# A change to a kernel

A Trainium2 kernel in Tile for eight cores. Each change is traced through the code before it is run; then its result is given, and at the end why.

## The inputs

From the reference program:

~~~python
kernel_name = 'mk_adaln_d1_jaxref_r4_de4731'
~~~

The reference program's inputs, by name, type and shape, before any split over the cores:

~~~text
L0_attn_x: bfloat16 [4, 1024, 512]
L0_attn_qn_g: bfloat16 [512]
L0_attn_qn_b: bfloat16 [512]
L0_attn_kvn_g: bfloat16 [512]
L0_attn_kvn_b: bfloat16 [512]
L0_attn_Wq: bfloat16 [512, 512]
L0_attn_bq: bfloat16 [512]
L0_attn_Wkv: bfloat16 [512, 1024]
L0_attn_bkv: bfloat16 [1024]
L0_attn_Wo: bfloat16 [512, 512]
L0_attn_bo: bfloat16 [512]
L0_attn_ln_g: bfloat16 [32]
L0_attn_ln_b: bfloat16 [32]
L0_ffn_w_gate: bfloat16 [2048, 512]
L0_ffn_w_up: bfloat16 [2048, 512]
L0_ffn_w_down: bfloat16 [512, 2048]
L0_c: bfloat16 [4, 512]
L0_wmod: bfloat16 [512, 3072]
~~~

## The kernel

This version passes the check below.

~~~python
from contextlib import ExitStack
import numpy as np
import ml_dtypes
import concourse.bass as bass
from concourse import mybir
from concourse.libnrt import (
    TRN2_NUM_CORES_PER_NODE,
    PhysicalAddress,
    get_dma_mask_from_physical,
    logical_to_physical_core_id,
)
from concourse.kernels.custom_comms.operand import DstId, remote_transfer
BF = mybir.dt.bfloat16
F32 = mybir.dt.float32
I32 = mybir.dt.int32
ALU = mybir.AluOpType
AF = mybir.ActivationFunctionType
ET = mybir.EngineType
ALL = [list(range(8))]
NODE = TRN2_NUM_CORES_PER_NODE
SHIFT = 36.0
GOOD = 8 * 8192 - 0.5
SCALE = 32.0 ** -0.5
def input_shard_spec():
    b = ("core_a", "core_b")
    e = ("core_a", "core_b", "hbm")
    return {
        "L0_attn_x": (b, None, None),
        "L0_ffn_w_gate": (e, None),
        "L0_ffn_w_up": (e, None),
        "L0_ffn_w_down": (None, e),
    }
def _tables():
    bf = ml_dtypes.bfloat16
    f = np.float32
    ident = np.eye(128, dtype=f)
    blk = np.kron(np.eye(4, dtype=f), np.ones((32, 32), f))
    cen = ident - blk / 32.0
    rot = np.zeros((128, 128), f)
    for i in range(64):
        rot[2 * i, 2 * i + 1] = -1.0
        rot[2 * i + 1, 2 * i] = 1.0
    cr = cen @ rot
    sel = np.kron(np.eye(4, dtype=f), np.ones((32, 1), f))
    selb = np.zeros((128, 512), f)
    for h in range(64):
        selb[h, 32 * (h % 16):32 * (h % 16) + 32] = 1.0
    consts = np.concatenate([ident, cen.T, cr.T, sel, selb], axis=1).astype(bf)
    freq = (np.arange(0, 32, 2, dtype=f) / f(32)) * np.log(f(30000.0)).astype(f)
    trig, mask = [], []
    for p in range(2):
        pos = (2 * np.arange(512) + p).astype(f)
        ang = (pos[:, None] * freq[None, :]).astype(f).astype(np.float64)
        ang = np.tile(np.repeat(ang, 2, axis=1), (1, 4)).T
        k = np.arange(128)[:, None]
        q = np.arange(128)[None, :]
        own = (k <= q).astype(f)
        oth = (k <= q).astype(f) if p == 1 else (k < q).astype(f)
        trig.append(np.concatenate([np.cos(ang), np.sin(ang)], axis=1))
        mask.append(np.concatenate([own, oth], axis=1))
    core = np.zeros((8, 4, 132), f)
    for r in range(8):
        core[r, r // 2, 0:128] = 1.0
        core[r, :, 128] = 0.25 if r in (0, 1, 6, 7) else 0.0
        core[r, :, 129] = 1.0 if r in (4, 5) else 0.0
    return consts, np.concatenate(trig, axis=0).astype(f), np.concatenate(mask, axis=0).astype(bf), core.reshape(32, 132)
def _phys(arm, rank):
    me = arm.logical
    return logical_to_physical_core_id(me - me % 8 + rank, arm.node_id_4, trn_type="TRN2")
def _send(cc, arm, rank, sem, src, dst):
    pd = _phys(arm, rank)
    mask = get_dma_mask_from_physical(arm.pa.phys, pd)
    pa = PhysicalAddress.from_phys(pd)
    cc.remote_dma_fused([remote_transfer(
        dst_ids=[DstId(rid=pa.rid, pnc=pa.pnc)], dma_engine_mask=mask,
        remote_sem=sem.sem, src=src, dst=dst)])
def _nmask(arm, src_rank, dst_rank):
    return bin(get_dma_mask_from_physical(_phys(arm, src_rank), _phys(arm, dst_rank))).count("1")
def kernel(tc, ins, outs):
    nc = tc.nc
    I = {k[3:]: v[:] for k, v in ins.items()}
    PE, V, S, G, SY = nc.tensor, nc.vector, nc.scalar, nc.gpsimd, nc.sync
    consts_np, trig_np, mask_np, core_np = _tables()
    d_const = nc.inline_tensor(consts_np, name="tab_const")
    d_trig = nc.inline_tensor(trig_np, name="tab_trig")
    d_mask = nc.inline_tensor(mask_np, name="tab_mask")
    d_core = nc.inline_tensor(core_np, name="tab_core")
    pid = nc.sync.partition_id()
    par = pid % 2
    PSUM = bass.MemoryType.PSUM
    with ExitStack() as es:
        pool = es.enter_context(tc.sbuf_pool(name="sb", bufs=1))
        wk = es.enter_context(tc.sbuf_pool(name="wk", bufs=2))
        psa = es.enter_context(tc.tile_pool(name="psa", bufs=3, space=PSUM))
        psv = es.enter_context(tc.tile_pool(name="psv", bufs=1, space=PSUM))
        pss = es.enter_context(tc.tile_pool(name="pss", bufs=2, space=PSUM))
        def sb(name, shape, dt=BF):
            return pool.tile(shape, dt, name=name)
        def pA(shape=(128, 512), dt=F32):
            return psa.tile(list(shape), dt, name="pa", tag="pa")
        def pS(shape=(128, 2, 512), dt=F32):
            return pss.tile(list(shape), dt, name="ps", tag="ps")
        x_sb = sb("x_sb", [128, 4, 512])
        rows = sb("rows", [40, 128])
        cst = sb("cst", [128, 900])
        trig = sb("trig", [128, 2, 512], F32)
        mtab = sb("mtab", [128, 2, 128])
        wm = sb("wm", [128, 4, 1024])
        wms = sb("wms", [128, 4, 256])
        core = sb("core", [4, 132], F32)
        wq = sb("wq", [128, 4, 512])
        wkk = sb("wkk", [128, 4, 512])
        wv = sb("wv", [128, 4, 512])
        wo = sb("wo", [128, 4, 512])
        wgu = sb("wgu", [128, 2, 2, 512])
        wg, wu = wgu[:, 0], wgu[:, 1]
        wd = sb("wd", [128, 4, 256])
        brow = sb("brow", [1, 1024])
        mine = sb("mine", [128, 3072])
        ev = [sb(f"ev{i}", [128, 8, 1024]) for i in range(3)]
        KV = 4 * 256 + 2 * 528
        kv = [sb(f"kv{f}", [128, KV]) for f in range(2)]
        kvr = [sb(f"kvr{f}", [128, KV]) for f in range(2)]
        fl_s = sb("fl_s", [1, 16], F32)
        fl_r = sb("fl_r", [1, 8, 16], F32)
        mm_s = sb("mm_s", [4, 2, 256])
        mm_r = sb("mm_r", [4, 8, 2, 256])
        ys = nc.dram_tensor("ys_gather", [4, 4, 128, 2, 512], BF, kind="Internal")
        ys2 = nc.dram_tensor("ys_again", [4, 4, 128, 2, 512], BF, kind="Internal")
        cc = es.enter_context(tc.collective(
            replica_groups=ALL, shared_outs=[*[e[:] for e in ev], *[k[:] for k in kvr], mm_r[:], fl_r[:], ys[:], ys2[:]], sems=12))
        with tc.manual_schedule(engines={ET.PE, ET.Activation, ET.DVE, ET.SP}):
            def v4(ap):
                return ap.rearrange("(k p) -> k p", p=128)
            G.dma_start(out=rows[0:16, :], in_=I["c"].rearrange("b (k p) -> (b k) p", p=128))
            SY.dma_start(out=cst[:], in_=d_const[:, :])
            wmv = I["wmod"].rearrange("(k p) n -> p k n", p=128)
            SY.dma_start(out=wm[:, :, 512:1024], in_=wmv[:, :, 512:1024])
            SY.dma_start(out=core[:], in_=d_core[bass.ds(pid * 4, 4), :])
            SY.dma_start(out=x_sb[:], in_=I["attn_x"][0].rearrange("(j p two) d -> p j (two d)", j=4, two=2)[:, :, bass.ds(par * 512, 512)])
            SY.dma_start(out=wm[:, :, 0:512], in_=wmv[:, :, 0:512])
            wkvv = I["attn_Wkv"].rearrange("(k p) n -> p k n", p=128)
            for i, n in enumerate(["attn_qn_g", "attn_qn_b", "attn_kvn_g", "attn_kvn_b", "attn_bq"]):
                G.dma_start(out=rows[16 + 4 * i:20 + 4 * i, :], in_=v4(I[n]))
            G.dma_start(out=rows[36:40, :], in_=v4(I["attn_bkv"][0:512]))
            lnrow = sb("lnrow", [2, 128])
            for i, n in enumerate(["attn_ln_g", "attn_ln_b"]):
                G.dma_start(out=lnrow[i:i + 1, :].rearrange("o (a d) -> o a d", a=4), in_=I[n].unsqueeze(0).unsqueeze(0).to_broadcast([1, 4, 32]))
            SY.dma_start(out=wg, in_=I["ffn_w_gate"].rearrange("(h p) d -> p h d", p=128))
            SY.dma_start(out=wu, in_=I["ffn_w_up"].rearrange("(h p) d -> p h d", p=128))
            SY.dma_start(out=wkk[:], in_=wkvv[:, :, 0:512])
            SY.dma_start(out=wd[:], in_=I["ffn_w_down"].rearrange("(k p) n -> p k n", p=128))
            SY.dma_start(out=wq[:], in_=I["attn_Wq"].rearrange("(k p) n -> p k n", p=128))
            SY.dma_start(out=trig[:], in_=d_trig[bass.ds(par * 128, 128), :].rearrange("p (c t) -> p c t", c=2))
            SY.dma_start(out=wv[:], in_=wkvv[:, :, 512:1024])
            SY.dma_start(out=wms[:], in_=wmv[:, :, bass.ds(pid * 256 + 1024, 256)])
            SY.dma_start(out=mtab[:], in_=d_mask[bass.ds(par * 128, 128), :].rearrange("p (c t) -> p c t", c=2))
            G.dma_start(out=brow[:, 0:512], in_=I["attn_bkv"][512:1024].unsqueeze(0))
            G.dma_start(out=brow[:, 512:1024], in_=I["attn_bo"].unsqueeze(0))
            SY.dma_start(out=wo[:], in_=I["attn_Wo"].rearrange("(k p) n -> p k n", p=128))
            ident = cst[:, 0:128]
            cenT = cst[:, 128:256]
            crT = cst[:, 256:384]
            sel = cst[:, 384:388]
            selb = cst[0:64, 388:900]
            ones_r = sb("ones_r", [1, 128])
            V.memset(ones_r[:], 1.0)
            for f in range(2):
                V.memset(kv[f][:, 1024:KV].rearrange("p (j h e) -> p j h e", j=2, h=16)[:, :, :, 32:33], 1.0)
            st1 = sb("st1", [128, 4, 2], F32)
            st2 = sb("st2", [128, 4, 2], F32)
            h_sb = sb("h_sb", [128, 4, 512])
            hnT = sb("hnT", [128, 4, 512])
            ca1 = sb("ca1", [128, 512])
            sa = sb("sa", [128, 512])
            c16 = sb("c16", [128, 16], F32)
            s_hi = sb("s_hi", [128, 4, 4])
            s_lo = sb("s_lo", [128, 4, 4])
            sbb = sb("sbb", [128, 4, 128])
            onehot = sb("onehot", [4, 128])
            nshift = sb("nshift", [128, 1], F32)
            V.memset(nshift[:], -SHIFT)
            ones_c = sb("ones_c", [128, 1], F32)
            V.memset(ones_c[:], 1.0)
            ones_cb = sb("ones_cb", [128, 1])
            V.memset(ones_cb[:], 1.0)
            V.memset(fl_s[:], 0.0)
            def stats(j, src, st):
                bs = wk.tile([128, 6], F32, name="bs")
                V.bn_stats(out=bs[:], in_=src[:, j, :])
                V.bn_aggr(out=st[:, j, :], in_=bs[:])
            def rsq_steps(v, y, t, it=2):
                V.tensor_scalar(out=t[:].bitcast(I32), in0=v.bitcast(I32), scalar1=1, scalar2=None, op0=ALU.logical_shift_right)
                yield
                V.tensor_scalar(out=y[:].bitcast(I32), in0=t[:].bitcast(I32), scalar1=-1.0, scalar2=float(0x5F3759DF), op0=ALU.mult, op1=ALU.add)
                yield
                for _ in range(it):
                    V.tensor_tensor(out=t[:], in0=y[:], in1=y[:], op=ALU.mult)
                    yield
                    V.scalar_tensor_tensor(out=t[:], in0=t[:], scalar=-0.5, in1=v, op0=ALU.mult, op1=ALU.mult)
                    yield
                    V.scalar_tensor_tensor(out=y[:], in0=t[:], scalar=1.5, in1=y[:], op0=ALU.add, op1=ALU.mult)
                    yield
            def run(*gens):
                gens = list(gens)
                while gens:
                    for g in list(gens):
                        try:
                            next(g)
                        except StopIteration:
                            gens.remove(g)
            def chain(*gens):
                for g in gens:
                    yield from g
            def rstd4(st, nm):
                v = wk.tile([128, 4], F32, name="rsv")
                y, t = sb("rs_y" + nm, [128, 4], F32), sb("rs_t" + nm, [128, 4], F32)
                V.tensor_scalar(out=v[:], in0=st[:, :, 1], scalar1=1e-5, scalar2=0.0, op0=ALU.add, op1=ALU.add)
                return y, rsq_steps(v[:], y, t)
            pc = pA((128, 16), BF)
            PE.transpose(pc[:], rows[0:16, :], ident[0:16, 0:16])
            pob = pA((128, 4), F32)
            ohc = sb("ohc", [128, 4], F32)
            V.tensor_copy(out=c16[:], in_=pc[:])
            th = sb("th", [128, 16], F32)
            S.activation(out=th[:], in_=c16[:], func=AF.Tanh, scale=0.5)
            V.tensor_copy(out=onehot[:], in_=core[:, 0:128])
            PE.matmul(pob[:], lhsT=onehot[:], rhs=ident[0:4, 0:4], start=True, stop=True)
            sl = sb("sl", [128, 16], F32)
            sown = sb("sown", [128, 4, 4], F32)
            sown1 = sb("sown1", [128, 4], F32)
            shv = s_hi[:].rearrange("p k b -> p b k")
            V.scalar_tensor_tensor(out=sl[:], in0=th[:], scalar=1.0, in1=c16[:], op0=ALU.add, op1=ALU.mult)
            V.tensor_copy(out=ohc[:], in_=pob[:])
            V.tensor_scalar(out=shv, in0=sl[:].rearrange("p (b k) -> p b k", b=4), scalar1=0.5, scalar2=0.0, op0=ALU.mult, op1=ALU.add)
            stats(0, x_sb, st1)
            V.tensor_tensor(out=sown[:], in0=s_hi[:], in1=ohc[:].unsqueeze(1).to_broadcast([128, 4, 4]), op=ALU.mult)
            V.reduce_sum(out=sown1[:], in_=sown[:], axis=mybir.AxisListType.X)
            V.tensor_copy(out=sbb[:], in_=sown1[:].unsqueeze(2).to_broadcast([128, 4, 128]))
            for j in range(1, 4):
                stats(j, x_sb, st1)
            r1, g1 = rstd4(st1, "a")
            run(g1)
            V.scalar_tensor_tensor(out=s_lo[:].rearrange("p k b -> p b k"), in0=sl[:].rearrange("p (b k) -> p b k", b=4), scalar=0.5, in1=shv, op0=ALU.mult, op1=ALU.subtract)
            for m, dst in ((1, ca1), (0, sa)):
                p = pA()
                for k in range(4):
                    PE.matmul(p[:], lhsT=sbb[:, k, :], rhs=wm[:, k, 512 * m:512 * m + 512], start=k == 0, stop=k == 3)
                if m == 1:
                    S.add(out=dst[:], in_=p[:], add=1.0)
                else:
                    S.copy(out=dst[:], in_=p[:])
            for j in (3, 0, 1, 2):
                V.tensor_scalar(out=h_sb[:, j], in0=x_sb[:, j], scalar1=st1[:, j, 0:1], scalar2=r1[:, j:j + 1], op0=ALU.subtract, op1=ALU.mult)
            G.tensor_tensor(out=h_sb[:, 3], in0=h_sb[:, 3], in1=ca1[:], op=ALU.mult)
            G.tensor_tensor(out=h_sb[:, 3], in0=h_sb[:, 3], in1=sa[:], op=ALU.add)
            colt = sb("colt", [128, 26], F32)
            pc = pA((128, 48), BF)
            PE.transpose(pc[:, 0:40], rows[0:40, :], ident[0:40, 0:40])
            PE.transpose(pc[:, 40:42], lnrow[:], ident[0:2, 0:2])
            V.tensor_copy(out=colt[:], in_=pc[:, 16:42])
            qg, qb, kg, kb = (colt[:, 4 * i:4 * i + 4] for i in range(4))
            lng, lnb = colt[:, 24:25], colt[:, 25:26]
            qkb = sb("qkb", [128, 2, 4])
            V.tensor_copy(out=qkb[:, 0], in_=qb)
            V.tensor_copy(out=qkb[:, 1], in_=kb)
            for h in range(2):
                pt = pA((128, 1024), BF)
                for n, w in enumerate((wg, wu)):
                    for k in range(4):
                        PE.transpose(pt[:, n * 512 + k * 128:n * 512 + k * 128 + 128], w[:, h, 128 * k:128 * k + 128], ident)
                S.copy(out=mine[:, 1024 * h:1024 * h + 1024], in_=pt[:])
            for j in range(4):
                if j < 3:
                    V.tensor_tensor(out=h_sb[:, j], in0=h_sb[:, j], in1=ca1[:], op=ALU.mult)
                    V.tensor_tensor(out=h_sb[:, j], in0=h_sb[:, j], in1=sa[:], op=ALU.add)
                stats(j, h_sb, st2)
            waits = []
            pt = pA((128, 1024), BF)
            for h in range(2):
                for k in range(4):
                    PE.transpose(pt[:, h * 512 + k * 128:h * 512 + k * 128 + 128], wd[:, k, 128 * h:128 * h + 128], ident)
            S.mul(out=mine[:, 2048:3072], in_=pt[:], mul=0.5)
            for i in range(3):
                n = cc.remote_dma_broadcast_einops(ev[i][:], mine[:, 1024 * i:1024 * i + 1024], remote_sem=cc.sems[7 + i], repeat="R p f -> S p R f")
                waits.append((cc.sems[7 + i], n, ev[i][:]))
            pb = pA((128, 8), F32)
            bqk = sb("bqk", [128, 8], F32)
            for g in range(4):
                for k in range(4):
                    PE.matmul(pb[:, 4 + g:5 + g], lhsT=wkk[:, k, 128 * g:128 * g + 128], rhs=qkb[:, 1, k:k + 1], start=k == 0, stop=k == 3)
            for k in range(4):
                G.tensor_scalar(out=wkk[:, k], in0=wkk[:, k], scalar1=kg[:, k:k + 1], scalar2=0.0, op0=ALU.mult, op1=ALU.add)
            for g in range(4):
                for k in range(4):
                    PE.matmul(pb[:, g:g + 1], lhsT=wq[:, k, 128 * g:128 * g + 128], rhs=qkb[:, 0, k:k + 1], start=k == 0, stop=k == 3)
            for k in range(4):
                G.tensor_scalar(out=wq[:, k], in0=wq[:, k], scalar1=qg[:, k:k + 1], scalar2=0.0, op0=ALU.mult, op1=ALU.add)
            bv2 = sb("bv2", [1, 512])
            def v_prep():
                pv = pA((1, 512), F32)
                for k in range(4):
                    PE.matmul(pv[:], lhsT=qkb[:, 1, k:k + 1], rhs=wv[:, k, :], start=k == 0, stop=False)
                PE.matmul(pv[:], lhsT=ones_r[:, 0:1], rhs=brow[:, 0:512], start=False, stop=True)
                S.copy(out=bv2[:], in_=pv[:])
                for k in range(4):
                    G.tensor_scalar(out=wv[:, k], in0=wv[:, k], scalar1=kg[:, k:k + 1], scalar2=0.0, op0=ALU.mult, op1=ALU.add)
            v_prep()
            if True:
                pm = pA((4, 256), F32)
                for i in range(8):
                    PE.matmul(pm[:], lhsT=(s_hi if i < 4 else s_lo)[:, i % 4, :], rhs=wms[:, i % 4, :], start=i == 0, stop=i == 7)
                m0 = wk.tile([4, 256], F32, name="xh")
                m1 = wk.tile([4, 256], F32, name="xh")
                m2 = wk.tile([4, 256], F32, name="m2", bufs=1)
                S.copy(out=m0[:], in_=pm[:])
            r2, g2_ = rstd4(st2, "b")
            run(g2_)
            for j in range(4):
                hn = wk.tile([128, 512], BF, name="hn")
                V.tensor_scalar(out=hn[:], in0=h_sb[:, j], scalar1=st2[:, j, 0:1], scalar2=r2[:, j:j + 1], op0=ALU.subtract, op1=ALU.mult)
                pt = pA((128, 4, 128), BF)
                for k in range(4):
                    PE.transpose(pt[:, k, :], hn[:, 128 * k:128 * k + 128], ident)
                S.copy(out=hnT[:, :, 128 * j:128 * j + 128], in_=pt[:])
            V.tensor_tensor(out=bqk[:], in0=pb[:], in1=colt[:, 16:24], op=ALU.add)
            ep = sb("ep", [128, 4], F32)
            V.tensor_tensor(out=ep[:], in0=st2[:, :, 0], in1=st2[:, :, 0], op=ALU.mult)
            V.tensor_tensor(out=ep[:], in0=ep[:], in1=st2[:, :, 1], op=ALU.add)
            V.tensor_scalar(out=ep[:], in0=ep[:], scalar1=1e-20, scalar2=512.0 * SCALE / 1e-5, op0=ALU.max, op1=ALU.mult)
            V.reciprocal(out=ep[:], in_=ep[:])
            def mod_dve():
                V.tensor_scalar(out=m1[:], in0=m0[:], scalar1=0.0, scalar2=2.0, op0=ALU.is_ge, op1=ALU.mult)
                V.scalar_tensor_tensor(out=m2[:], in0=m0[:], scalar=-1.0, in1=m0[:], op0=ALU.mult, op1=ALU.max)
                V.tensor_scalar(out=m2[:], in0=m2[:], scalar1=core[:, 128:129], scalar2=0.0, op0=ALU.max, op1=ALU.add)
                V.tensor_scalar(out=m1[:], in0=m1[:], scalar1=-1.0, scalar2=0.0, op0=ALU.add, op1=ALU.add)
                V.tensor_tensor(out=m0[:], in0=m1[:], in1=m2[:], op=ALU.mult)
                V.tensor_scalar(out=m0[:], in0=m0[:], scalar1=core[:, 129:130], scalar2=0.0, op0=ALU.add, op1=ALU.add)
                V.tensor_copy(out=mm_s[:, 0], in_=m0[:])
                V.tensor_tensor(out=mm_s[:, 1], in0=m0[:], in1=mm_s[:, 0], op=ALU.subtract)
                n0 = cc.remote_dma_broadcast_einops(mm_r[:].rearrange("p r c n -> p r (c n)"), mm_s[:].rearrange("p c n -> p (c n)"), remote_sem=cc.sems[0], repeat="R p f -> S p R f")
                waits.append((cc.sems[0], n0, mm_r[:]))
                yield
            run(mod_dve())
            qT = sb("qT", [128, 4, 512])
            kTv = [kv[f][:, 0:1024].rearrange("p (g t) -> p g t", g=4) for f in range(2)]
            vAv = [kv[f][:, 1024:KV].rearrange("p (j h e) -> p j h e", j=2, h=16) for f in range(2)]
            kTr = [kvr[f][:, 0:1024].rearrange("p (g t) -> p g t", g=4) for f in range(2)]
            vAr = [kvr[f][:, 1024:KV].rearrange("p (j h e) -> p j h e", j=2, h=16) for f in range(2)]
            Q = {}
            def proj(w, f):
                wt, off = (wkk, 4) if w == "k" else (wq, 0)
                t0 = 256 * f
                t1 = wk.tile([128, 4, 256], BF, name="t1")
                t2 = wk.tile([128, 4, 256], BF, name="t2")
                tr = [trig[:, c, t0:t0 + 256].unsqueeze(1).to_broadcast([128, 2, 256]) for c in range(2)]
                for gp in range(2):
                    pa = pA((128, 2, 256))
                    A = wk.tile([128, 2, 256], F32, name="Aqk", bufs=3)
                    for g in (2 * gp, 2 * gp + 1):
                        for k in range(4):
                            PE.matmul(pa[:, g % 2], lhsT=wt[:, k, 128 * g:128 * g + 128], rhs=hnT[:, k, t0:t0 + 256], start=k == 0, stop=k == 3)
                    for g in (2 * gp, 2 * gp + 1):
                        S.activation(out=A[:, g % 2], in_=pa[:, g % 2], func=AF.Identity, bias=bqk[:, off + g:off + g + 1])
                    G.tensor_tensor(out=t2[:, 2 * gp:2 * gp + 2], in0=A[:], in1=tr[1], op=ALU.mult)
                    V.tensor_tensor(out=t1[:, 2 * gp:2 * gp + 2], in0=A[:], in1=tr[0], op=ALU.mult)
                Q[w, f] = (t1, t2)
                yield
            def rot(w, f):
                t1, t2 = Q[w, f]
                pr = pS((128, 4, 256))
                if f == 0:
                    rc = wk.tile([128, 4, 256], F32, name="rc" + w, bufs=1)
                elif w == "k":
                    rc = wgu[:].rearrange("p a b d -> p (a b d)").bitcast(F32).rearrange("p (g t) -> p g t", g=4)
                else:
                    rc = wkk[:].rearrange("p a d -> p (a d)").bitcast(F32).rearrange("p (g t) -> p g t", g=4)
                sq = wk.tile([128, 4, 256], BF, name="sq" + w, bufs=1)
                for gp in range(2):
                    PE.matmul(pr[:, 2 * gp:2 * gp + 2], lhsT=cenT, rhs=t1[:, 2 * gp:2 * gp + 2], start=True, stop=False)
                    PE.matmul(pr[:, 2 * gp:2 * gp + 2], lhsT=crT, rhs=t2[:, 2 * gp:2 * gp + 2], start=False, stop=True)
                S.activation(out=sq[:], in_=pr[:], func=AF.Square)
                S.copy(out=rc[:], in_=pr[:])
                Q[w, f] = (rc, sq)
                yield
            def var(f):
                pq = pA((128, 2, 2, 16))
                vv = wk.tile([128, 2, 2, 16], F32, name="vv", bufs=1)
                for i, w in enumerate("kq"):
                    rc, sq = Q[w, f]
                    for j in range(2):
                        for g in range(4):
                            PE.matmul(pq[:, j, i, 4 * g:4 * g + 4], lhsT=sq[:, g, 128 * j:128 * j + 128], rhs=sel, start=True, stop=True)
                V.scalar_tensor_tensor(out=vv[:].rearrange("p j w h -> p j (w h)"), in0=pq[:].rearrange("p j w h -> p j (w h)"), scalar=1.0 / 32.0,
                                       in1=ep[:, 2 * f:2 * f + 2].unsqueeze(2).to_broadcast([128, 2, 32]), op0=ALU.mult, op1=ALU.add)
                y = wk.tile([128, 2, 2, 16], F32, name="rs_yqk", bufs=1)
                t = wk.tile([128, 2, 2, 16], F32, name="rs_tqk", bufs=1)
                yield from (rsq_steps(vv[:].rearrange("p j w h -> p (j w h)"), y[:].rearrange("p j w h -> p (j w h)"), t[:].rearrange("p j w h -> p (j w h)")))
                rr = wk.tile([128, 2, 2, 2, 16], BF, name="rr", bufs=1)
                V.tensor_copy(out=rr[:, :, :, 0, :], in_=y[:])
                V.tensor_tensor(out=rr[:, :, :, 1, :], in0=y[:], in1=rr[:, :, :, 0, :], op=ALU.subtract)
                Q["rr", f] = rr
                yield
            def bct(f):
                rr = Q["rr", f]
                prr = pA((64, 2, 128), BF)
                for j in range(2):
                    PE.transpose(prr[:, j, :], rr[:, j].rearrange("p w c h -> p (w c h)"), ident)
                rrT = wk.tile([64, 256], BF, name="rrT", bufs=1)
                V.tensor_copy(out=rrT[:], in_=prr[:].rearrange("h j t -> h (j t)"))
                Q["rrT", f] = rrT
                yield
            def scale(w, f):
                rrT, rc = Q["rrT", f], Q[w, f][0]
                o = 0 if w == "k" else 32
                t0 = 256 * f
                for gp in range(2):
                    pg = pA((128, 2, 256))
                    for g2 in range(2):
                        g = 2 * gp + g2
                        PE.matmul(pg[:, g2], lhsT=selb[o:o + 32, 128 * g:128 * g + 128], rhs=rrT[o:o + 32, :], start=True, stop=True, tile_position=(o, 0))
                    if w == "k":
                        V.scalar_tensor_tensor(out=kTv[f][:, 2 * gp:2 * gp + 2, :], in0=pg[:], scalar=lng, in1=rc[:, 2 * gp:2 * gp + 2], op0=ALU.mult, op1=ALU.mult)
                    else:
                        q_ = wk.tile([128, 2, 256], F32, name="Aqk", bufs=3)
                        V.scalar_tensor_tensor(out=q_[:], in0=pg[:], scalar=lng, in1=rc[:, 2 * gp:2 * gp + 2], op0=ALU.mult, op1=ALU.mult)
                        V.tensor_scalar(out=qT[:, 2 * gp:2 * gp + 2, t0:t0 + 256], in0=q_[:], scalar1=lnb, scalar2=0.0, op0=ALU.add, op1=ALU.add)
                    yield
            def v_gen(f):
                for j in range(2):
                    pa = pA()
                    for k in range(4):
                        PE.matmul(pa[:], lhsT=hnT[:, k, 256 * f + 128 * j:256 * f + 128 * j + 128], rhs=wv[:, k, :], start=k == 0, stop=False)
                    PE.matmul(pa[:], lhsT=ones_r[:], rhs=bv2[:], start=False, stop=True)
                    S.copy(out=vAv[f][:, j, :, 0:32], in_=pa[:].rearrange("p (h e) -> p h e", h=16))
                    yield
            def exchange(f):
                for arm in tc.SwitchCoreId([ET.Pool], n=NODE):
                    r = arm.logical % 8
                    _send(cc, arm, r ^ 1, cc.sems[1 + f], kv[f][:], kvr[f][:])
                    cc.wait_inc(cc.sems[1 + f], _nmask(arm, r ^ 1, r), acquire=[kvr[f][:]])
                yield
            ga = sb("ga", [128, 512], F32)
            gb = sb("gb", [128, 512], F32)
            cbsb = sb("cbsb", [128, 8], F32)
            x2 = sb("x2", [128, 4, 512], F32)
            def mod_rest():
                for s0, dst in ((0, ga), (6, gb)):
                    p = pA()
                    for c in range(2):
                        PE.matmul(p[:], lhsT=onehot[:], rhs=mm_r[:, s0:s0 + 2, c, :], start=c == 0, stop=c == 1)
                    S.copy(out=dst[:], in_=p[:])
                    yield
                pc = pA((128, 8))
                for i in range(8):
                    s0 = (4 if i < 4 else 2) + (i % 4) // 2
                    for c in range(2):
                        PE.matmul(pc[:, i:i + 1], lhsT=mm_r[:, s0, c, 128 * (i % 2):128 * (i % 2) + 128], rhs=onehot[:, 0:1], start=c == 0, stop=c == 1)
                V.tensor_copy(out=cbsb[:], in_=pc[:])
                yield
            lall = sb("lall", [128, 4, 2, 8], F32)
            h2T = h_sb
            def normalise(po, hh, atok, l):
                ao = wk.tile([128, 8, 33], F32, name="ao")
                V.tensor_copy(out=ao[:], in_=po[:])
                V.reciprocal(out=l, in_=ao[:, :, 32])
                V.tensor_tensor(out=atok[:, :, 2 * hh:2 * hh + 2, :].rearrange("p g r e -> p r g e"),
                                in0=ao[:, :, 0:32].rearrange("p (r g) e -> p r g e", r=2),
                                in1=l.rearrange("p (r g) -> p r g", r=2).unsqueeze(3).to_broadcast([128, 2, 4, 32]), op=ALU.mult)
            def out_proj(jq, atok):
                pt = pA((128, 4, 128), BF)
                for g in range(4):
                    PE.transpose(pt[:, g, :], atok[:, g].rearrange("p r e -> p (r e)"), ident)
                aT = wk.tile([128, 4, 128], BF, name="aT")
                V.tensor_copy(out=aT[:], in_=pt[:])
                yield
                yield
                pa = pA()
                for g in range(4):
                    PE.matmul(pa[:], lhsT=aT[:, g, :], rhs=wo[:, g, :], start=g == 0, stop=False)
                PE.matmul(pa[:], lhsT=ones_r[:], rhs=brow[:, 512:1024], start=False, stop=True)
                tf = wk.tile([128, 512], F32, name="Aqk", bufs=3)
                V.tensor_tensor(out=tf[:], in0=pa[:], in1=ga[:], op=ALU.mult)
                V.tensor_tensor(out=x2[:, jq], in0=tf[:], in1=x_sb[:, jq], op=ALU.add)
                yield jq
            def attn(jqs):
                units = [(jq, hh) for jq in jqs for hh in range(2)]
                state = {}
                todo = []
                def av(job):
                    jq, hh, n, n_kb, s, j, pt = job
                    if n == 0:
                        state["po"] = psv.tile([128, 8, 33], F32, name="po", tag="pv")
                    po = state["po"]
                    vt = (vAv, vAr)[s][j // 2]
                    for rr in range(2):
                        for g in range(4):
                            PE.matmul(po[:, rr * 4 + g, :], lhsT=pt[:, rr, g, :], rhs=vt[:, j % 2, 4 * g + 2 * hh + rr, :],
                                      start=n == 0 and rr == 0 and g == 0, stop=n == n_kb - 1 and rr == 1 and g == 3, skip_group_check=True)
                    if n == n_kb - 1:
                        if hh == 0:
                            state["atok"] = wk.tile([128, 4, 4, 32], BF, name="hn")
                        normalise(po, hh, state["atok"], lall[:, jq, hh, :])
                        if hh == 1:
                            state["out"] = out_proj(jq, state["atok"])
                masks = []
                def mask(pt, s):
                    pv_ = pt[:].rearrange("p r g q -> p (r g) q")
                    V.tensor_tensor(out=pv_, in0=pv_, in1=mtab[:, s, :].unsqueeze(1).to_broadcast([128, 8, 128]), op=ALU.mult)
                def out_step():
                    if "out" in state:
                        try:
                            return next(state["out"])
                        except StopIteration:
                            del state["out"]
                for jq, hh in units:
                    kbs = [(s, j) for j in range(jq, -1, -1) for s in (0, 1)]
                    for n, (s, j) in enumerate(kbs):
                        kt = (kTv, kTr)[s][j // 2]
                        ps = pS()
                        for g in range(4):
                            for rr in range(2):
                                r = 2 * hh + rr
                                PE.matmul(ps[:, rr, 128 * g:128 * g + 128], lhsT=kt[32 * r:32 * r + 32, g, 128 * (j % 2):128 * (j % 2) + 128],
                                          rhs=qT[32 * r:32 * r + 32, g, 128 * jq:128 * jq + 128], start=True, stop=True, tile_position=(32 * r, 0))
                        pt = wk.tile([128, 2, 4, 128], BF, name="pt", bufs=6)
                        S.activation(out=pt[:].rearrange("p r g q -> p r (g q)"), in_=ps[:], func=AF.Exp, scale=SCALE, bias=nshift[:])
                        if j == jq:
                            masks.append((pt, s))
                        todo.append((jq, hh, n, len(kbs), s, j, pt))
                        done = out_step()
                        if len(todo) > 3:
                            av(todo.pop(0))
                        while len(masks) > (1 if jq and j == jq else 0):
                            mask(*masks.pop(0))
                        yield done
                while masks:
                    mask(*masks.pop(0))
                while todo:
                    done = out_step()
                    av(todo.pop(0))
                    yield done
                while "out" in state:
                    yield out_step()
            def ln2(j):
                st = wk.tile([128, 2], F32, name="st3")
                bs = wk.tile([128, 6], F32, name="bs")
                V.bn_stats(out=bs[:], in_=x2[:, j])
                V.bn_aggr(out=st[:], in_=bs[:])
                yield
                v = wk.tile([128, 1], F32, name="rsv2")
                r, t = wk.tile([128, 1], F32, name="rs_y2"), wk.tile([128, 1], F32, name="rs_t2")
                V.tensor_scalar(out=v[:], in0=st[:, 1:2], scalar1=1e-5, scalar2=0.0, op0=ALU.add, op1=ALU.add)
                for i, _ in enumerate(rsq_steps(v[:], r, t)):
                    if i % 4 == 3:
                        yield
                xh = wk.tile([128, 512], BF, name="xh")
                V.tensor_scalar(out=xh[:], in0=x2[:, j], scalar1=st[:, 0:1], scalar2=r[:], op0=ALU.subtract, op1=ALU.mult)
                for _ in range((1, 2, 2, 8)[j]):
                    yield
                pt = pA((128, 4, 128), BF)
                for g in range(4):
                    PE.transpose(pt[:, g, :], xh[:, 128 * g:128 * g + 128], ident)
                for g in range(4):
                    V.tensor_scalar(out=h2T[:, g, 128 * j:128 * j + 128], in0=pt[:, g, :], scalar1=cbsb[:, g:g + 1], scalar2=cbsb[:, 4 + g:5 + g], op0=ALU.mult, op1=ALU.add)
                yield
            ov = outs[0][:].rearrange("b (j t) d -> j b (t d)", j=4)
            oi = outs[0][0].rearrange("(j p two) d -> j two p d", j=4, two=2)
            def store(jt, y):
                SY.dma_start(out=oi[jt, 0], in_=hnT[:, jt])
                SY.dma_start(out=oi[jt, 1], in_=y[jt, 0, :, 1, :])
                SY.dma_start(out=ov[jt, 1:4], in_=y[jt, 1:4].rearrange("b p two d -> b (p two d)"))
            def some(g, n):
                for _ in range(n):
                    try:
                        next(g)
                    except StopIteration:
                        return
                    yield
            def send_y(jt, sem):
                for arm in tc.SwitchCoreId([ET.Pool, ET.SP], n=NODE):
                    r = arm.logical % 8
                    if r:
                        _send(cc, arm, 0, cc.sems[sem], hnT[:, jt], ys[jt, r // 2, :, r % 2, :])
                    else:
                        cc.wait_inc(cc.sems[sem], sum(_nmask(arm, q, 0) for q in range(1, 8)), acquire=[ys[jt]])
                        store(jt, ys)
            gTv = wm[:].rearrange("p k (a t) -> p (k a) t", t=256)
            wide = {"on": False, "n": 0}
            def ffn(jt, send=True):
                gT = gTv[:, :, 128 * (jt % 2):128 * (jt % 2) + 128]
                pend = []
                def gate():
                    for u, tt, pp in pend:
                        V.scalar_tensor_tensor(out=tt[:], in0=tt[:], scalar=1.0, in1=pp[:, 0, :], op0=ALU.add, op1=ALU.mult)
                        V.tensor_tensor(out=gT[:, u:u + 2, :], in0=tt[:].rearrange("p (h t) -> p h t", h=2), in1=pp[:, 1, :].rearrange("p (h t) -> p h t", h=2), op=ALU.mult)
                    pend.clear()
                for u in range(0, 16, 2):
                    wide["n"] += 1
                    if wide["on"] and wide["n"] % 3:
                        pp = pS((128, 2, 256))
                    else:
                        pp = pA((128, 2, 256))
                    for q in range(2):
                        for i in range(2):
                            h, R = (u + i) // 8, (u + i) % 8
                            for k in range(4):
                                c0 = 512 * q + 128 * k
                                PE.matmul(pp[:, q, 128 * i:128 * i + 128], lhsT=ev[h][:, R, c0:c0 + 128], rhs=h2T[:, k, 128 * jt:128 * jt + 128], start=k == 0, stop=k == 3)
                        if not q:
                            gate()
                            yield 0.55, 0.13
                    tt = wk.tile([128, 256], BF, name="tt", bufs=3)
                    S.activation(out=tt[:], in_=pp[:, 0, :], func=AF.Tanh, scale=0.5)
                    pend.append((u, tt, pp))
                    yield 0.55, 0.13
                gate()
                pa = pA()
                for i in range(16):
                    h, R = i // 8, i % 8
                    PE.matmul(pa[:], lhsT=gT[:, i, :], rhs=ev[2][:, R, 512 * h:512 * h + 512], start=i == 0, stop=i == 15)
                    if i % 2 == 1 and i < 15:
                        yield 0.55, 0.0
                tf = wk.tile([128, 512], F32, name="Aqk", bufs=3)
                V.tensor_tensor(out=tf[:], in0=pa[:], in1=gb[:], op=ALU.mult)
                V.tensor_tensor(out=hnT[:, jt], in0=tf[:], in1=x2[:, jt], op=ALU.add)
                if send:
                    send_y(jt, 3 + jt)
                yield 0.55, 0.0
            run(chain(proj("k", 0), proj("q", 0), rot("k", 0), proj("k", 1), rot("q", 0), proj("q", 1)))
            for sem, n, ap in reversed(waits):
                cc.wait_inc(sem, n, acquire=[ap])
            run(var(0), chain(rot("k", 1), v_gen(0)))
            run(chain(rot("q", 1), bct(0), scale("k", 0)))
            run(exchange(0))
            run(var(1), scale("q", 0))
            att = attn((0, 1, 2, 3))
            fill = chain(v_gen(1), bct(1), scale("k", 1), exchange(1), mod_rest(), scale("q", 1))
            norms, ready = [], []
            t_pe = t_act = 0.0
            steps = 0
            live = True
            last = None
            def step(q):
                try:
                    return next(q[0])
                except StopIteration:
                    q.pop(0)
                    return None
            while live or norms or len(ready) > 1 or (ready and last is None):
                if live and (t_act <= t_pe + 0.9 or not ready):
                    try:
                        done = next(att)
                        t_pe = max(t_pe, t_act - 1.0) + 0.5
                        t_act = max(t_act, t_pe) + 1.0
                    except StopIteration:
                        live, done = False, None
                        okm = wk.tile([128, 64], BF, name="okm", bufs=1)
                        lf = lall[:].rearrange("p j h r -> p (j h r)")
                        V.tensor_scalar(out=okm[:], in0=lf, scalar1=1e-34, scalar2=1.0, op0=ALU.is_ge, op1=ALU.mult)
                        V.scalar_tensor_tensor(out=okm[:], in0=lf, scalar=1e30, in1=okm[:], op0=ALU.is_le, op1=ALU.mult)
                        wide["on"] = True
                    steps += 1
                    for _ in range(1):
                        if fill is not None and next(fill, "end") == "end":
                            fill = None
                    if done is not None:
                        norms.append((done, ln2(done)))
                    tick = True
                else:
                    tick = not live
                    if ready:
                        c = step(ready)
                        if c:
                            t_pe, t_act = t_pe + c[0], t_act + c[1]
                if tick and norms:
                    jt, g = norms[0]
                    if next(g, "end") == "end":
                        norms.pop(0)
                        ready.append(ffn(jt))
                        if jt == 3:
                            last = 3
            ffb = chain(*ready)
            run(some(ffb, 4))
            pf = psv.tile([1, 64], F32, name="pf", tag="pv")
            PE.matmul(pf[:], lhsT=ones_cb[:], rhs=okm[:], start=True, stop=True)
            V.reduce_sum(out=fl_s[:, 0:1], in_=pf[:], axis=mybir.AxisListType.X)
            nf = cc.remote_dma_broadcast_einops(fl_r[:], fl_s[:], remote_sem=cc.sems[10], repeat="R p f -> S p R f")
            cc.wait_inc(cc.sems[10], nf, acquire=[fl_r[:]])
            run(some(ffb, 8))
            ftot = wk.tile([1, 1], F32, name="ftot", bufs=1)
            fbad = wk.tile([1, 1], I32, name="fbad", bufs=1)
            V.reduce_sum(out=ftot[:], in_=fl_r[:, :, 0], axis=mybir.AxisListType.X)
            V.tensor_scalar(out=fbad[:], in0=ftot[:], scalar1=GOOD, scalar2=1.0, op0=ALU.is_lt, op1=ALU.mult)
            run(ffb)
            bad = nc.values_load(fbad[0:1, 0:1], min_val=0, max_val=1)
            with tc.If(bad != 0):
                mT = wk.tile([128, 2, 128], F32, name="Aqk", bufs=3)
                mneg = wk.tile([128, 2, 128], F32, name="Aqk", bufs=3)
                pm = pA((128, 2, 128), BF)
                for c in range(2):
                    PE.transpose(pm[:, c, :], mtab[:, c, :], ident)
                V.tensor_copy(out=mT[:], in_=pm[:])
                V.tensor_scalar(out=mneg[:], in0=mT[:], scalar1=1e30, scalar2=-1e30, op0=ALU.mult, op1=ALU.add)
                for jq in range(4):
                    kbs = [(c, j) for j in range(jq + 1) for c in (0, 1)]
                    w = 128 * len(kbs)
                    atok = wk.tile([128, 4, 4, 32], BF, name="hn")
                    for hh in range(2):
                        po = psv.tile([128, 8, 33], F32, name="po", tag="pv")
                        for i in range(8):
                            rr, g = i // 4, i % 4
                            r = 2 * hh + rr
                            ps = pS((128, 1024))
                            for n, (c, j) in enumerate(kbs):
                                kt = (kTv, kTr)[c][j // 2]
                                PE.matmul(ps[:, 128 * n:128 * n + 128], lhsT=qT[32 * r:32 * r + 32, g, 128 * jq:128 * jq + 128],
                                          rhs=kt[32 * r:32 * r + 32, g, 128 * (j % 2):128 * (j % 2) + 128], start=True, stop=True, tile_position=(32 * r, 0))
                            ss = wk.tile([128, 1024], F32, name="rck", bufs=1)
                            V.tensor_copy(out=ss[:, 0:w], in_=ps[:, 0:w])
                            dg = ss[:, w - 256:w].rearrange("p (c t) -> p c t", c=2)
                            V.tensor_tensor(out=dg, in0=dg, in1=mT[:], op=ALU.mult)
                            V.tensor_tensor(out=dg, in0=dg, in1=mneg[:], op=ALU.add)
                            mx = wk.tile([128, 1], F32, name="mx")
                            V.reduce_max(out=mx[:], in_=ss[:, 0:w], axis=mybir.AxisListType.X)
                            V.tensor_scalar(out=mx[:], in0=mx[:], scalar1=-SCALE, scalar2=0.0, op0=ALU.mult, op1=ALU.add)
                            pp = wk.tile([128, 1024], BF, name="pt", bufs=6)
                            S.activation(out=pp[:, 0:w], in_=ss[:, 0:w], func=AF.Exp, scale=SCALE, bias=mx[:])
                            pt_ = pA((128, 8, 128), BF)
                            for n in range(len(kbs)):
                                PE.transpose(pt_[:, n, :], pp[:, 128 * n:128 * n + 128], ident)
                            pT = wk.tile([128, 8, 128], BF, name="pt", bufs=6)
                            V.tensor_copy(out=pT[:, 0:len(kbs)], in_=pt_[:, 0:len(kbs)])
                            for n, (c, j) in enumerate(kbs):
                                PE.matmul(po[:, i, :], lhsT=pT[:, n, :], rhs=(vAv, vAr)[c][j // 2][:, j % 2, 4 * g + r, :],
                                          start=i == 0 and n == 0, stop=i == 7 and n == len(kbs) - 1, skip_group_check=True)
                        normalise(po, hh, atok, lall[:, jq, hh, :])
                    run(out_proj(jq, atok))
                for jt in range(4):
                    run(ln2(jt))
                    run(ffn(jt, send=False))
                for arm in tc.SwitchCoreId([ET.Pool, ET.SP], n=NODE):
                    r = arm.logical % 8
                    if r:
                        for jt in range(4):
                            _send(cc, arm, 0, cc.sems[11], hnT[:, jt], ys2[jt, r // 2, :, r % 2, :])
                    else:
                        cc.wait_inc(cc.sems[11], 4 * sum(_nmask(arm, q, 0) for q in range(1, 8)), acquire=[ys2[:]])
                        for jt in range(4):
                            store(jt, ys2)
~~~

## The check

Each version is built for the chip and then run in the instruction-level simulator with its race detector on. The run must end, and the outputs must be finite and agree with the reference within bounds. A version can fail by a data race, a semaphore race, a deadlock, NaN or inf, wrong values, a read of memory that it has not written, or a refusal by the build. The simulator fills memory that was never written with NaN and refuses most reads of bytes that still belong to an earlier tile. Tile gives a tile its slot at its first write; tiles of one tag take their slots in the order in which the code first writes them, while other ready work may be reordered; a deadlock over slots is found when the kernel is built.

## Change 1, to the kernel above

~~~diff
--- before.py
+++ after.py
@@ -419,6 +419,7 @@
                     for g2 in range(2):
                         g = 2 * gp + g2
                         PE.matmul(pg[:, g2], lhsT=selb[o:o + 32, 128 * g:128 * g + 128], rhs=rrT[o:o + 32, :], start=True, stop=True, tile_position=(o, 0))
+                    yield
                     if w == "k":
                         V.scalar_tensor_tensor(out=kTv[f][:, 2 * gp:2 * gp + 2, :], in0=pg[:], scalar=lng, in1=rc[:, 2 * gp:2 * gp + 2], op0=ALU.mult, op1=ALU.mult)
                     else:
@@ -479,6 +480,7 @@
                 for g in range(4):
                     PE.matmul(pa[:], lhsT=aT[:, g, :], rhs=wo[:, g, :], start=g == 0, stop=False)
                 PE.matmul(pa[:], lhsT=ones_r[:], rhs=brow[:, 512:1024], start=False, stop=True)
+                yield
                 tf = wk.tile([128, 512], F32, name="Aqk", bufs=3)
                 V.tensor_tensor(out=tf[:], in0=pa[:], in1=ga[:], op=ALU.mult)
                 V.tensor_tensor(out=x2[:, jq], in0=tf[:], in1=x_sb[:, jq], op=ALU.add)
~~~

### Trace

1. Hunk 1, `scale`: a `yield` between the two `PE.matmul` writes of `pg` (tag `pa`, 3 PSUM slots) and the `V` reads that write `kTv[f]` or `qT`. Hunk 2, `out_proj`: a `yield` between the matmuls into `pa` (same tag) and the `V` read that makes `tf` and `x2[:, jq]`. No shape, semaphore or index changes. What changes is the order in which instructions are emitted, and how long a `pa` tile stays open.

2. First trips of hunk 1, before the main loop. `run(chain(rot("q", 1), bct(0), scale("k", 0)))` has one generator, so the extra yield interleaves nothing. In `run(var(1), scale("q", 0))`, `var` writes and reads `pq` before its first yield. Then `pg` is open over a few DVE steps of `rsq_steps`, and one or two `pa` slots are used. `qT[..., 0:256]` is complete when that `run` returns. These trips are clean.

3. Slots in the main loop: can a fourth `pa` tile wait on a reader that is behind it? Before `ready` fills, the open tiles are `out_proj`'s `pa`, at most one `pg`, and one tile that is read in its own step, such as `prr` or `v_gen`'s `pa`. That is three. Later `ffn` holds `pp` in `pend`; its next `pp` is followed by `gate()`, which reads the old one, so with `out_proj`'s `pa` the count is again three. `ln2` writes and reads `pt` in one step. No cycle appears.

4. Is an unfinished `out_proj` overwritten in `state["out"]`? It now takes four productive `next` calls and a fifth that ends it. The `av` calls lag by three steps. The next `out_proj` is made eight or more steps later, since jq=1 has 2 × 4 key blocks. The final `while "out" in state` drains the last one and still yields `jq`. Nothing is lost.

5. Does the longer `fill` still keep ahead of `att`? Each main-loop pass runs `next(att)` first and then one `next(fill, "end")`. `ready` is empty early, so `not ready` sends every pass to `att`. Fill steps by hand after the change: `v_gen(1)` 1–2, `bct(1)` 3, `scale("k", 1)` 4–7, `exchange(1)` 8, `mod_rest` 9–11, `scale("q", 1)` 12–15. Before the change each `scale` took two steps, so `scale("q", 1)` stood at 10–11.

6. The `att` steps by hand: `kbs` has 2(jq+1) entries, over two `hh`. So jq=0 takes steps 1–4, jq=1 takes 5–12, and jq=2 starts at step 13. The first `out_proj` is created at step 7; its calls fall at 8, 9, 10 (matmul) and 11 (`V`, yields 0). It reads `ga`, emitted at fill step 9, so that one is in order. `ln2(0)` enters `norms` at step 11 and cannot reach `ready` by 13, so steps 12 and 13 remain one `att` step and one fill step each.

7. Step 13 of `att` is jq=2, hh=0, n=0. It emits `rhs=qT[32 * r:32 * r + 32, g, 128 * jq:128 * jq + 128]`, columns 256 to 383, for g = 0..3. Who writes those columns? Only `qT[:, 2 * gp:2 * gp + 2, t0:t0 + 256]` with f=1, t0=256. Its gp=0 write is emitted in fill step 13, after `next(att)` of the same pass; gp=1 follows in fill step 15. `scale("q", 0)` wrote only columns 0 to 255, and no memset touches `qT`.

8. Could Tile delay the matmul until the write? Its dependencies follow program order: a write emitted later than a read is ordered after that read. PE and DVE are also under `manual_schedule`. The read therefore comes first on every schedule. At `att` steps 14 and 15, g = 2 and 3 are still unwritten as well.

9. The keys for that step: `kTv[1]` is finished at fill step 7 and `kTr[1]` is received at 8, so only `qT` is missing. `qT` is a `bufs=1` tile with a name of its own, so nothing earlier in the code gave those bytes values.

10. If the read were let through, its values would spread through `Exp` into `lall`, whose `is_ge` test may then select the fallback under `tc.If`. That could recompute the result, but only after the unwritten read has taken place, and it does not undo that read.

11. Ranking: slots and `out_proj` hold. The certain fault is the step-13 query read of `qT` columns 256–383 before their first write, on every schedule. The forecast is a read of never-written memory.

Verdict before the run: it reads memory that it has not written, or goes out of bounds (chance of passing: 4 in 100).

### Result

The version read memory that it had not written, or went out of bounds.

~~~text
concourse.bass_interp.WorkerFailure: Worker process crashed during simulation: 1 (exit code 1), 2 (exit code 1), 3 (exit code 1), 4 (exit code 1), 5 (exit code 1), 6 (exit code 1), 7 (exit code 1), 8 (exit code 1)
Worker 1 raised RuntimeError: Attempt to read data for sbuf tensor qT_438 (id: 80) accessed memory that's uninitialized
(The other workers' errors are in this exception's `raised`, and on stderr.)
~~~

## Trying a fix

Step 7 found this fault: the uninitialized sbuf tensor qT_438 is its `qT`, read at columns 256 to 383, and workers 1 to 8 all crash. A repair must finish all 15 `fill` steps by pass 12; reordering alone fails, because `ga` is also needed early.

~~~diff
--- before.py
+++ after.py
@@ -664,5 +664,5 @@
                         wide["on"] = True
                     steps += 1
-                    for _ in range(1):
+                    for _ in range(2):
                         if fill is not None and next(fill, "end") == "end":
                             fill = None
~~~

Two fill steps per pass end the 15 steps in pass 8, so both `qT` writes precede pass 13, and `ga` comes in pass 5. The last `pg` is read in pass 8, before `out_proj` opens its matmul tile in pass 10, so three `pa` slots suffice. The risk is an exchange fault in the parts that the crash hid; both new yields stay, and the earlier `exchange(1)` still follows its writers. Chance of passing: 90 in 100.

The patched version passed the check.

The run confirms the patched order; it was not run on a chip, and neither yield was tested alone. The patch cures the fault and keeps both yields, giving up one fill step per pass. "reordering alone fails" and "all 15 `fill` steps by pass 12" are too strong: `ga` at 8, `scale("q", 1)` 9–12, `exchange(1)` 13, and the rest of `mod_rest` later would also meet the order, not run.

## Why change 1 failed

The rule comes from the check's statement: a version can fail by a read of memory that it has not written. Before the change `scale("q", 1)` took fill steps 10–11, ahead of pass 13, which protected these columns. A chip would be harmed too: the code orders the read ahead of the write, so the scores would use whatever those bytes held; the `bad` fallback recomputes only when the range flags trip (not run).

The trace in hindsight. The forecast was right. Steps 5 to 7 decided it.

Step 2 is false in "`pg` is open over a few DVE steps": `run` alternates its two generators, so each `pg` spans one `var` step between its matmuls and its read. The conclusion there does not depend on it.

The kernel reached simulation, so no build-time slot deadlock stopped it. Step 10's fallback path stays open: the simulation stopped first. The patched version keeps the longer-held `pa` tiles of step 3: each `pg` in the main loop still spans one `next(att)`, and `out_proj` still holds its tile across its new yield.

To carry over. When a yield is added inside a generator that is advanced once per step of a consumer loop, recount the step at which its last producer runs against the first consumer step that reads that output, since emission order decides which comes first.
